# A change to a kernel

A Trainium2 kernel in raw Bass. Each change is traced through the code before it is run; then its result is given, and at the end why.

## The inputs

From the reference program:

~~~python
kernel_name = 'mk_perceiver_d1_seqx_r2_f9faf3'
~~~

The reference program's inputs, by name, type and shape:

~~~text
x: float32 [16, 64, 512]
ctx_1024: float32 [16, 512, 512]
L0_xattn_Wq: float32 [512, 1024]
L0_xattn_bq: float32 [1024]
L0_xattn_Wk: float32 [512, 1024]
L0_xattn_bk: float32 [1024]
L0_xattn_Wv: float32 [512, 1024]
L0_xattn_bv: float32 [1024]
L0_xattn_Wo: float32 [1024, 512]
L0_xattn_bo: float32 [512]
L0_xattn_ln_gamma: float32 [512]
L0_xattn_ln_beta: float32 [512]
L0_attn_Wq: float32 [512, 512]
L0_attn_bq: float32 [512]
L0_attn_Wk: float32 [512, 512]
L0_attn_bk: float32 [512]
L0_attn_Wv: float32 [512, 512]
L0_attn_bv: float32 [512]
L0_attn_Wo: float32 [512, 512]
L0_attn_bo: float32 [512]
L0_ffn_W1: float32 [8, 512, 2048]
L0_ffn_b1: float32 [8, 2048]
L0_ffn_W2: float32 [8, 2048, 512]
L0_ffn_b2: float32 [8, 512]
L0_ffn_Wr: float32 [512, 8]
L0_ffn_br: float32 [8]
~~~

## The kernel

This version passes the check below. Parts that the changes do not touch are left out, as marked.

~~~python
from contextlib import ExitStack
import numpy as np
import concourse.bass as bass
from concourse import mybir
F32 = mybir.dt.float32
F32R = mybir.dt.float32r
BF16 = mybir.dt.bfloat16
U32 = mybir.dt.uint32
I32 = mybir.dt.int32
ALU = mybir.AluOpType
ACT = mybir.ActivationFunctionType
AX = mybir.AxisListType.X
KB = 1024
P = 128
def perceiver_block(nc, a, out):
    B, TB, D = 16, 64, 512
    T = B * TB
    NT = T // P
    KD = D // P
# ... lines 20 to 25 left out
    E, HID = 8, 2048
    NI = HID // P
# ... lines 28 to 30 left out
    with ExitStack() as stack:
        base = -(-nc.sbuf_base // 64) * 64
        def place(name, kb, shape, dt=F32):
            return nc.alloc_sbuf_tensor_at(name, shape, dt, offset=base + int(kb * KB))
        psum = stack.enter_context(nc.psum_tensor("psum", [P, 8, 512], F32))
        bank = [psum[:, i, :] for i in range(8)]
        small_at = [0]
        def small(name, shape, dt=F32):
# ... lines 39 to 49 stand in the diff
        mv = small("mv", [P, NT, 2])
        rstd = small("rstd", [P, NT])
        nmr = small("nmr", [P, NT])
        bst = small("bst", [P, 4, 6])
        mv2 = small("mv2", [P, 4, 2])
        rstd2 = small("rstd2", [P, 4, 2])
        mhalf = small("mhalf", [P, 2])
        smn, ssum, srec = (small(n, [P, 3]) for n in ("smn", "ssum", "srec"))
# ... lines 58 to 66 stand in the diff
        Wv = [place(f"Wv{i}", c0 + 64 + 16 * i, [P, KD, HV], F32R) for i in range(2)]
        o = c0 + 108
# ... lines 69 to 80 left out
        x1 = place("x1", c0 + 32, [P, NT, D])
# ... lines 82 to 88 left out
        Wa = [[place(f"Wa{w}{i}", o + 16 + 16 * w + 8 * i, [P, KD, D], F32R) for i in range(2)] for w in range(4)]
        s0 = c0 + 48
# ... lines 91 to 97 stand in the diff
        qk = [place(f"qk{w}", s0 + 22 + 2 * w, [P, D]) for w in range(2)]
        rtmp = [place(f"rtmp{w}", s0 + 26 + 2 * w, [P, D]) for w in range(2)]
# ... lines 100 to 103 left out
        PT2 = [place(f"PT2{r}", s0 + 42 + 2 * r, [P, D]) for r in range(2)]
        s2 = o + 80
# ... lines 106 to 128 stand in the diff
        slots = [(kb, kb + 4) for kb in ([o + 16 + 8 * i for i in range(6)] + [o, o + 8, s0, s0 + 28, s0 + 36])]
        slots += [(kb, kb + 4) for kb in (o + 64, o + 72, s0 + 8, s0 + 20)]
        slots.append((s0 + 44, c0 + 44))
        Wh = [[place(f"Wh{n}{i}", kb[i], [P, 1024], F32R) for i in range(2)] for n, kb in enumerate(slots)]
# ... lines 133 to 135 left out
        def sem(name):
            return stack.enter_context(nc.semaphore(name))
# ... lines 138 to 147 left out
        w12 = a["W12"]
        L_WQ, L_CTX0, L_WV, L_WK, L_CTX, L_WO, L_WA, L_E = 0, 4, 6, 10, 14, 44, 48, 56
        raw_of = [n % 3 for n in range(L_E + 10)] + [n % 4 for n in range(2 * E * NI - 10)]
        raw_turn = [raw_of[:n].count(r) for n, r in enumerate(raw_of)]
        def ctx_load(b, c):
# ... lines 153 to 160 stand in the diff
        split_hi = sem("split_hi")
        split_done = [sem(f"split_done{r}") for r in range(4)]
        x_stats, x_pow, x_normal, bq_scaled = sem("x_stats"), sem("x_pow"), sem("x_normal"), sem("bq_scaled")
# ... lines 164 to 172 left out
        c_psum, c_sum, ya_stat, ya_pow, c_norm = (sem(n) for n in ("c_psum", "c_sum", "ya_stat", "ya_pow", "c_norm"))
        x1_done, x1_stat, x1_pow, x1_shift = (sem(n) for n in ("x1_done", "x1_stat", "x1_pow", "x1_shift"))
        nx_done, nxT_psum, nxT_hi, nxT_lo = (sem(n) for n in ("nx_done", "nxT_psum", "nxT_hi", "nxT_lo"))
        d_vectors_in, r_in, router_zero = (sem(n) for n in ("d_vectors_in", "r_in", "router_zero"))
        qkv_psum, qk_done, rope_sin, rope_cos, rope_done = (sem(n) for n in ("qkv_psum", "qk_done", "rope_sin", "rope_cos", "rope_done"))
        v2_done = sem("v2_done")
        qkT_psum, qT2_done, kT2_done = sem("qkT_psum"), sem("qT2_done"), sem("kT2_done")
# ... lines 180 to 196 stand in the diff
        def turned_at(i):
# ... lines 198 to 205 stand in the diff
                dst = raw[r][:] if len(src.shape) == 2 else raw[r][:].rearrange("p (a b) -> p a b", a=src.shape[1])
                if raw_turn[n]:
                    sp.wait_ge(split_done[r], raw_turn[n])
                sp.dma_start(dst, src).then_inc(raw_loaded[r], 16)
            sp.dma_start(ident[:], a["ident"]).then_inc(ident_in, 16)
            for h in range(4):
                sp.dma_start(xs[:, 2 * h:2 * h + 2, :], x_in[:, 2 * h:2 * h + 2, :]).then_inc(x_loaded[h], 16)
                if h < 3:
# ... lines 214 to 221 stand in the diff
                    fetch(ctx_load(b, c), a["ctxT"][b, :, 2 * c:2 * c + 2, :])
            fetch_ctx(0)
            for first, src in ((L_WV, "Wv"), (L_WK, "Wk")):
                for k in range(KD):
# ... lines 226 to 233 stand in the diff
            for dst, name in ((bob, "bo"), (gab, "gamma"), (beb, "beta")):
                sp.dma_start(dst[:], a[name].partition_broadcast(P)).then_inc(c_vectors_in, 16)
# ... lines 236 to 241 left out
            for t in range(NT):
# ... lines 243 to 245 left out
                if t == 1:
                    for v in range(4):
                        sp.dma_start(absb[v][:], a[("abq", "abk", "abv", "abo")[v]].partition_broadcast(P)).then_inc(d_vectors_in, 16)
# ... lines 249 to 281 stand in the diff
                    fetch(w_load(q, i), w12[q, i])
            sp.wait_ge(count_done, 2)
            most = sp.value_load(count[0:1, E:E + 1], min_val=0, max_val=T)
            with sp.If(most > WIDE):
                for q in range(E, 2 * E):
# ... lines 287 to 293 stand in the diff
        SEEDS = 16 * (NT + CH)
        def tensor_program(pe):
# ... lines 296 to 299 left out
            def transposes(dst, srcs):
                for n, s in enumerate(srcs):
                    mm = pe.transpose(dst[:, n * P:(n + 1) * P], s, ident[:])
                return mm
# ... lines 304 to 455 left out
            def d_out(t):
# ... lines 457 to 459 left out
                products(bank[1], split_pairs([pair(o2, slice(None), g) for g in range(4)],
                                              [pair(Wa[3], slice(None), g) for g in range(4)])).then_inc(d_psum, 1)
# ... lines 462 to 490 stand in the diff
                if pair_of == 0:
# ... lines 492 to 503 left out
            def d_weigh(t):
# ... lines 505 to 510 left out
                for g in range(4):
                    for h in range(4):
                        for b2 in range(2):
                            keys = slice(64 * b2, 64 * b2 + 64)
                            at = g * P + 64 * (h % 2)
                            mm = pe.matmul(bank[b2][32 * h:32 * h + 32, g * TB:(g + 1) * TB], vn[t % 2][keys, g * P + 32 * h:g * P + 32 * h + 32],
                                           PT2[h // 2][keys, at:at + TB], start=True, stop=True)
                mm.then_inc(o2_psum, 1)
# ... lines 519 to 526 stand in the diff
                    turn_p(i - 1, 0)
# ... lines 528 to 538 left out
                if d_on(i, 1):
# ... lines 540 to 567 stand in the diff
                    pe.wait_ge(x2_done, NT)
# ... lines 569 to 612 left out
        def vector_program(v):
            def split_lo(n, lo, hi):
                r = raw_of[n]
                src = raw[r][:] if len(lo.shape) == 2 else raw[r][:].rearrange("p (a b) -> p a b", a=lo.shape[1])
                v.wait_ge(split_hi, n + 1)
                v.tensor_tensor(lo, src, hi, ALU.subtract).then_inc(split_done[r], 1)
# ... lines 619 to 775 left out
            def d_share(t, pair_of):
                n = 2 * t + pair_of
                v.wait_ge(s2_exp, n + 1)
                v.reciprocal(rc2[:, pair_of, :], sm2[:, pair_of, :]).then_inc(s2_recip, 1)
# ... lines 780 to 833 stand in the diff
                v.wait_ge(x1_bias, t + 1)
                v.tensor_tensor(x1[:, t, :], bank[1], x1[:, t, :], ALU.add).then_inc(x2_done, 1)
# ... lines 836 to 840 left out
                v.bn_aggr(mv2[:, ring, :], bst[:, ring, :]).then_inc(x2_stat, 1)
                v.wait_ge(x2_stat, 3 * t + 2)
                v.tensor_scalar(rstd2[:, ring, 0:1], mv2[:, ring, 1:2], EPS, None, ALU.add).then_inc(x2_stat, 1)
# ... lines 844 to 862 stand in the diff
                if d_on(i, 1):
# ... lines 864 to 868 left out
                if d_on(i, 2):
# ... lines 870 to 881 stand in the diff
                        v.wait_ge(o2_psum, i - 1)
# ... lines 883 to 913 stand in the diff
                    if i < NI:
                        hi, lo = (x[:, 0:width] for x in hs[n % 3])
                        v.wait_ge(gelu_done, n + 1)
                        if n >= 3:
                            v.wait_ge(y_psum, n - 2)
# ... lines 919 to 934 stand in the diff
                with v.If(rows_of[q] > NARROW):
# ... lines 936 to 948 left out
        def scalar_program(s):
            def split_high(n, hi):
                r = raw_of[n]
                src = raw[r][:] if len(hi.shape) == 2 else raw[r][:].rearrange("p (a b) -> p a b", a=hi.shape[1])
                s.wait_ge(raw_loaded[r], 16 * (raw_turn[n] + 1))
                s.activation(hi, src, ACT.Copy).then_inc(split_hi, 1)
# ... lines 955 to 1075 left out
            def slot_left(i):
                if i < 6:
                    s.wait_ge(qkv_psum, 3 * (NT - 1) + i // 2 + 1)
                elif i < 8:
                    s.wait_ge(c_psum, NT)
                elif i == 8:
                    s.wait_ge(x1_bias, NT)
                    s.wait_ge(v2_done, NT)
                elif i == 9:
                    s.wait_ge(rope_done, 2 * NT)
                    s.wait_ge(s2_psum, 2 * NT)
                    s.wait_ge(o2_psum, NT)
                elif i == 10:
                    s.wait_ge(s2_psum, 2 * NT)
# ... lines 1090 to 1109 stand in the diff
                if t:
                    s.wait_ge(p2T_psum, n - 1)
                    s.wait_ge(s2_recip, n - 1)
                for j in range(8):
                    act = s.activation(P2[pair_of][:, j, :], bank[5 + pair_of][:, j * TB:(j + 1) * TB], ACT.Exp, bias=nm2[:, pair_of, j:j + 1],
                                       scale=SCALE2, accum_out=sm2[:, pair_of, j:j + 1])
                act.then_inc(s2_exp, 1)
            def turned_p(t, pair_of):
                s.wait_ge(p2T_psum, 2 * t + pair_of + 1)
# ... lines 1119 to 1136 stand in the diff
                if d_on(i, 2):
# ... lines 1138 to 1142 left out
                if d_on(i, 1):
                    t = i - 1
                    s.wait_ge(o2_psum, t + 1)
                    if t:
# ... lines 1147 to 1153 stand in the diff
                        s.wait_ge(s2_psum, 2 * i)
                    s.activation(qT2[:], bank[3].rearrange("p (g q) -> p g q", g=4), ACT.Copy).then_inc(qT2_done, 1)
# ... lines 1156 to 1165 stand in the diff
                    s.wait_ge(h_psum, NI * (q - 1))
                elif c == 0:
                    s.wait_ge(qkv_psum, 3 * NT)
                s.wait_ge(xgT_psum, CH * q + c + 1)
                s.activation(xgT[q % 2][0][:, :, c * P:(c + 1) * P], src, ACT.Copy).then_inc(xgT_hi, 1)
            def split_next(q, i):
# ... lines 1172 to 1187 stand in the diff
                    col = (q % E) * NI + i
                    s.wait_ge(h_psum, n + 1)
# ... lines 1190 to 1215 stand in the diff
                with s.If(rows_of[q] > NARROW):
# ... lines 1217 to 1229 left out
        def gpsimd_program(g):
            def split_lo(n, lo, hi):
                r = raw_of[n]
                src = raw[r][:] if len(lo.shape) == 2 else raw[r][:].rearrange("p (a b) -> p a b", a=lo.shape[1])
                g.wait_ge(split_hi, n + 1)
                g.tensor_tensor(lo, src, hi, ALU.subtract).then_inc(split_done[r], 1)
# ... lines 1236 to 1266 left out
            for t in range(NT + 2):
# ... lines 1268 to 1274 left out
                if t + 1 < NT:
# ... lines 1276 to 1342 stand in the diff
                with g.If(rows_of[q] > NARROW):
# ... lines 1344 to 1346 left out
                        job(q, MIDDLE, q + 1 < E)
# ... lines 1348 to 1354 stand in the diff
        block.sync(sync_program)
# ... lines 1356 to 1359 left out
def rope_tables():
# ... lines 1361 to 1371 left out
    sin[:, 0::2] *= -1
# ... lines 1373 to 1391 stand in the diff
    from concourse.bass_utils import run_bass_kernel_spmd
    g = {k: np.asarray(v) for k, v in inputs.items()}
    E, D, HID = g["L0_ffn_W1"].shape
# ... lines 1395 to 1419 left out
~~~

## The check

Each version is built for the chip and then run in the instruction-level simulator with its race detector on. The run must end, and the outputs must be finite and agree with the reference within bounds. A version can fail by a data race, a semaphore race, a deadlock, NaN or inf, wrong values, a read of memory that it has not written, or a refusal by the build. The simulator fills memory that was never written with NaN and refuses most reads of bytes that still belong to an earlier tile.

## Change 1, to the kernel above

~~~diff
--- before.py
+++ after.py
@@ -39,11 +39,10 @@
             kb = small_at[0]
             n = int(np.prod(shape[1:])) * (2 if dt == BF16 else 4)
             small_at[0] += -(-n // 32) / 32
-            assert small_at[0] <= 3
+            assert small_at[0] <= 3.375
             return place(name, kb, shape, dt)
         ident = small("ident", [P, P])
         b1c = small("b1c", [P, E * NI])
-        wT = small("wT", [E, P])
         bqc = small("bqc", [P, NJ])
         bqs = small("bqs", [P, NJ])
         bkc = small("bkc", [P, NJ])
@@ -58,9 +57,17 @@
         mx2, nm2, sm2, rc2 = (small(n, [P, 2, 8]) for n in ("mx2", "nm2", "sm2", "rc2"))
         brb = small("brb", [P, E])
         rt = small("rt", [P, 6, E])
+        best = small("best", [P, E], U32)
+        gap, gap_exp, both_exp = (small(n, [P, 1]) for n in ("gap", "gap_exp", "both_exp"))
+        rank_of = small("rank_of", [P, 2])
+        slot = small("slot", [P, NT, 2], U32)
+        count = small("count", [P, 16], I32)
+        expert_of, row_of = small("expert_of", [P, E]), small("row_of", [P, 1])
+        before = small("before", [P, P], BF16)
+        ones = small("ones", [P, P], BF16)
         maskb = small("maskb", [P, NT, E], BF16)
         maskc = small("maskc", [P, NT, E], BF16)
-        c0 = 3
+        c0 = 3.375
         QO = place("QO", c0, [P, NJ, T])
         raw = [place(f"raw{i}", c0 + 96 + 4 * i if i < 3 else c0 + 40, [P, 1024]) for i in range(4)]
         Wk = [place(f"Wk{i}", c0 + 32 + 16 * i, [P, KD, HV], F32R) for i in range(2)]
@@ -91,7 +98,6 @@
         absb = [place(f"absb{w}", s0 + 2 * w, [P, D]) for w in range(4)]
         cosb = place("cosb", s0 + 8, [P, D])
         sinb = place("sinb", s0 + 10, [P, D])
-        nx2 = place("nx2", s0 + 12, [P, D])
         wrp = place("wrp", s0 + 14, [P, KD, P])
         r0 = s0 + 16
         x2c = place("x2c", s0 + 20, [P, KD, P])
@@ -106,23 +112,14 @@
         o2 = [place(f"o2{i}", s2 + 10 + 2 * i, [P, 4, P], F32R) for i in range(2)]
         NARROW, MIDDLE, WIDE = 256, 384, 512
         CH = WIDE // P
-        SLOTS = E * T
-        table = nc.dram_tensor("route_table", (2 * SLOTS, 2), U32).ap()
-        x2n_dram = nc.dram_tensor("x2n_rows", (T + CH * P, D), F32).ap()
-        before = place("before", r0, [P, P], BF16)
-        ones = place("ones", r0 + 0.25, [P, P], BF16)
-        entry = place("entry", r0 + 0.5, [P, NT, E, 2], U32)
-        entry_w = entry[:].bitcast(F32)
-        slot = place("slot", r0 + 1, [P, NT, E], U32)
-        tab = place("tab", r0 + 1.25, [P, E, T // P, 2], U32)
-        slot_base = place("slot_base", r0 + 2, [P, NT, E])
-        spare = place("spare", r0 + 2.25, [P, NT, E])
-        count = place("count", r0 + 1.75 + 2 / 32, [P, 16], I32)
-        rank_i = place("rank_i", r0 + 1.75 + 4 / 32, [P, E], I32)
-        rank_lo = place("rank_lo", r0 + 1.75 + 5 / 32, [P, E], I32)
-        rank_hi = place("rank_hi", r0 + 1.75 + 6 / 32, [P, E], I32)
-        slot_f = place("slot_f", r0 + 1.75 + 7 / 32, [P, E])
-        b2s = place("b2s", s0 + 46, [E, D])
+        SLOTS, ROW, META = E * T, D + 8, 5
+        lists = nc.dram_tensor("expert_rows", (SLOTS, ROW), F32).ap()
+        nx2 = [place(f"nx2{r}", o + 80 + 2.0625 * r, [P, ROW]) for r in range(3)]
+        meta = small("meta", [P, 2, CH, META])
+        share = small("share", [P, 2, CH, 2])
+        weight = small("weight", [P, 2, CH])
+        row_at = small("row_at", [P, 2, CH], U32)
+        b2b = [place(f"b2b{r}", r0 + 2 * r, [P, D]) for r in range(2)]
         xgT = [[place(f"xgT{r}{i}", c0 + 16 * r + 8 * i, [P, KD, WIDE], F32R) for i in range(2)] for r in range(2)]
         xg = [place(f"xg{c}", c0 + 32 + 2 * c, [P, D]) for c in range(CH)]
         ys = xg
@@ -153,8 +150,6 @@
             return (L_CTX0 if b == 0 else L_CTX + 2 * (b - 1)) + c
         def w_load(q, i):
             return L_E + q * NI + i
-        def lo_on_vector(q, i):
-            return q > 0 or i >= 8 or i % 3 == 2
         mhalf_set, ident_in, columns_in = sem("mhalf_set"), sem("ident_in"), sem("columns_in")
         x_loaded = [sem(f"x_loaded{h}") for h in range(4)]
         raw_loaded = [sem(f"raw_loaded{r}") for r in range(4)]
@@ -180,17 +175,17 @@
         s2_psum, s2_max, s2_exp, s2_recip, p2_done = (sem(n) for n in ("s2_psum", "s2_max", "s2_exp", "s2_recip", "p2_done"))
         p2T_psum, p2T_done, o2_psum, o2_hi, o2_lo = (sem(n) for n in ("p2T_psum", "p2T_done", "o2_psum", "o2_hi", "o2_lo"))
         x1_bias, d_psum, x2_done, x2_stat, x2_pow = (sem(n) for n in ("x1_bias", "d_psum", "x2_done", "x2_stat", "x2_pow"))
-        e_norm, x2n_stored, x2T_psum, x2T_done, lg_psum = (sem(n) for n in ("e_norm", "x2n_stored", "x2T_psum", "x2T_done", "lg_psum"))
-        route_step, route_exp, seen, rank_psum, slot_step = (sem(n) for n in ("route_step", "route_exp", "seen", "rank_psum", "slot_step"))
-        wT_psum, wT_done, seed_psum, acc_done, out_seeded = (sem(n) for n in ("wT_psum", "wT_done", "seed_psum", "acc_done", "out_seeded"))
+        e_norm, pad_zero, x2T_psum, x2T_done, lg_psum = (sem(n) for n in ("e_norm", "pad_zero", "x2T_psum", "x2T_done", "lg_psum"))
+        route_step, route_exp, seen, rank_psum, rank_done, slot_step = (sem(n) for n in ("route_step", "route_exp", "seen", "rank_psum", "rank_done", "slot_step"))
+        rows_sent = [sem(f"rows_sent{r}") for r in range(3)]
+        out_seeded = sem("out_seeded")
         spares_in, e_in, count_psum, count_done = sem("spares_in"), sem("e_in"), sem("count_psum"), sem("count_done")
-        listed = [sem(f"listed{e_}") for e_ in range(E)]
-        gathered = sem("gathered")
+        rows_in = [sem(f"rows_in{c}") for c in range(CH)]
+        meta_in, b2_in, weight_step, ys_bias = (sem(n) for n in ("meta_in", "b2_in", "weight_step", "ys_bias"))
         xgT_psum, xgT_hi, xgT_lo = sem("xgT_psum"), sem("xgT_hi"), sem("xgT_lo")
         h_psum, gelu_done, h_hi, h_lo = sem("h_psum"), sem("gelu_done"), sem("h_hi"), sem("h_lo")
         y_psum, y_done, out_added, scattered = sem("y_psum"), sem("y_done"), sem("out_added"), sem("scattered")
         out_wide = [sem(f"out_wide{q}") for q in range(2 * E)]
-        LISTED = 16 * NT
         LAG = 2
         def chunk_share(width, c):
             return {NARROW: (2, 2), MIDDLE: (2, 1, 1), WIDE: (1, 1, 1, 1)}[width][c]
@@ -198,8 +193,8 @@
             return {7: 0, 9: 1, 11: 2, 13: 3}.get(i)
         def d_on(i, k):
             return 0 <= i - k < NT
-        def ahead(i):
-            return range(4 * (i - NT), 4 * (i - NT) + 4) if NT <= i < NT + 2 else ()
+        def sent(t):
+            return 32 * (t // 3 + 1)
         def sync_program(sp):
             def fetch(n, src):
                 r = raw_of[n]
@@ -214,8 +209,6 @@
                     fetch(L_WQ + h, a["Wq"][h * P:(h + 1) * P, :])
             for dst, name in ((bqc, "bq"), (bkc, "bk"), (b1c, "b1")):
                 sp.dma_start(dst[:], a[name]).then_inc(columns_in, 16)
-            sp.dma_start(table[0:SLOTS, :].rearrange("(p c) two -> p (c two)", p=P), a["table0"]).then_inc(spares_in, 16)
-            sp.dma_start(x2n_dram[T:T + CH * P, :], a["x"][0:CH * P, :]).then_inc(spares_in, 16)
             fetch(L_WQ + 3, a["Wq"][3 * P:4 * P, :])
             def fetch_ctx(b):
                 for c in range(2):
@@ -226,8 +219,10 @@
                     fetch(first + k, a[src][k * P:(k + 1) * P, :])
             sp.wait_ge(q_psum, 2 * NJ)
             sp.dma_start(bvb[:], a["bv"].partition_broadcast(P)).then_inc(bv_in, 16)
-            for b in range(1, B):
-                fetch_ctx(b)
+            for b in range(B):
+                if b:
+                    fetch_ctx(b)
+                sp.dma_start(lists[b * WIDE:(b + 1) * WIDE, :], a["spare_rows"]).then_inc(spares_in, 16)
             for c in range(4):
                 fetch(L_WO + c, wo_in[:, 2 * c:2 * c + 2, :])
             sp.wait_ge(o_psum, NS)
@@ -249,33 +244,22 @@
                     sp.dma_start(cosb[:], a["cos"]).then_inc(d_vectors_in, 16)
                     sp.dma_start(sinb[:], a["sin"]).then_inc(d_vectors_in, 16)
                     sp.dma_start(brb[:], a["br"].partition_broadcast(P)).then_inc(r_in, 16)
+                    for dst, name in ((before, "before"), (ones, "ones"), (expert_of, "expert_of"), (row_of, "row_of")):
+                        sp.dma_start(dst[:], a[name]).then_inc(e_in, 16)
                     sp.wait_ge(router_zero, 1)
                     sp.dma_start(wrp[:, :, 0:E], a["Wr"].rearrange("(k p) e -> p k e", p=P)).then_inc(r_in, 16)
                 if t + 1 < NT:
                     residual(t + 1)
             for i in range(3):
                 fetch(w_load(0, i), w12[0, i])
-            for i in range(NT + 2):
-                if i == 1:
-                    sp.wait_ge(x1_done, NT)
-                    sp.wait_ge(c_psum, NT)
-                    sp.wait_ge(nxT_psum, NT)
-                    for dst, name in ((b2s, "b2"), (before, "before"), (ones, "ones"), (entry, "entry"), (slot_base, "slot_base"), (spare, "spare")):
-                        sp.dma_start(dst[:], a[name]).then_inc(e_in, 16)
-                if d_on(i, 3):
-                    store_seed(sp, i - 3)
-                for n in ahead(i)[0:2]:
-                    fetch(w_load(0, n + 3), w12[0, n + 3])
-                if d_on(i, 2):
-                    t = i - 2
-                    sp.wait_ge(e_norm, t + 1)
-                    sp.dma_start(x2n_dram[t * P:(t + 1) * P, :], nx2[:]).then_inc(x2n_stored, 16)
-                for n in ahead(i)[2:4]:
-                    fetch(w_load(0, n + 3), w12[0, n + 3])
+            for t in range(NT - 1):
+                store_seed(sp, t)
+            fetch(w_load(0, 3), w12[0, 3])
             store_seed(sp, NT - 1)
-            for i in range(11, NI):
+            for i in range(4, NI):
                 if i == 13:
                     sp.wait_ge(out_seeded, SEEDS)
+                    sp.wait_ge(e_norm, NT)
                 fetch(w_load(0, i), w12[0, i])
             for q in range(1, E):
                 for i in range(NI):
@@ -287,7 +271,7 @@
                     for i in range(NI):
                         fetch(w_load(q, i), w12[q - E, i])
         def store_seed(sp, t):
-            sp.wait_ge(acc_done, t + 1)
+            sp.wait_ge(x2_done, t + 1)
             sp.dma_start(out[t * P:(t + 1) * P, :], x1[:, t, :]).then_inc(out_seeded, 16)
             if t < CH:
                 sp.dma_start(out[T + t * P:T + (t + 1) * P, :], x1[:, t, :]).then_inc(out_seeded, 16)
@@ -462,29 +446,20 @@
             def turn_x2(t):
                 pe.wait_ge(e_norm, t + 1)
                 if t:
-                    pe.wait_ge(acc_done, t)
-                transposes(bank[7], [nx2[:, k * P:(k + 1) * P] for k in range(KD)]).then_inc(x2T_psum, 1)
+                    pe.wait_ge(slot_step, 3 * t)
+                transposes(bank[7], [nx2[t % 3][:, k * P:(k + 1) * P] for k in range(KD)]).then_inc(x2T_psum, 1)
             def logits(t):
                 if t == 0:
                     pe.wait_ge(r_in, 32)
                 pe.wait_ge(x2T_done, t + 1)
                 products(bank[7][:, 0:P], [(x2c[:, k, :], wrp[:, k, :]) for k in range(KD)]).then_inc(lg_psum, 1)
-            def seed_turn(t):
-                pe.wait_ge(route_step, 9 * t + 9)
-                pe.wait_ge(slot_step, 7 * t + 1)
-                if t == NT - 1:
-                    pe.wait_ge(count_done, 2)
-                pe.transpose(bank[7][0:E, 0:P], entry_w[:, t, :, 1], ident[:]).then_inc(wT_psum, 1)
             def rank(t):
                 if t == 0:
-                    pe.wait_ge(e_in, 96)
-                pe.wait_ge(route_step, 9 * t + 5)
+                    pe.wait_ge(e_in, 64)
+                pe.wait_ge(route_step, 11 * t + 8)
                 pe.wait_ge(seen, t + 1)
                 pe.matmul(bank[7][:, 256:256 + E], before[:], maskb[:, t, :], start=True, stop=False)
                 pe.matmul(bank[7][:, 256:256 + E], ones[:], maskc[:, t, :], start=False, stop=True).then_inc(rank_psum, 1)
-            def seed(t):
-                pe.wait_ge(wT_done, t + 1)
-                pe.matmul(bank[7], wT[:], b2s[:], start=True, stop=True).then_inc(seed_psum, 1)
             def turn_p(t, pair_of):
                 flat = P2[pair_of][:].rearrange("p j k -> p (j k)")
                 pe.wait_ge(p2_done, 2 * t + pair_of + 1)
@@ -519,8 +494,6 @@
             for i in range(NT + 2):
                 if 0 < i < NT:
                     project(i, 0)
-                if d_on(i, 3):
-                    seed(i - 3)
                 if 0 < i < NT:
                     project(i, 1)
                 if d_on(i, 1):
@@ -540,28 +513,24 @@
                     d_out(i - 1)
                 if d_on(i, 0):
                     d_scores(i)
-                if d_on(i, 2) and i - 2 < NT - 1:
+                if d_on(i, 2):
                     rank(i - 2)
-                    seed_turn(i - 2)
-            rank(NT - 1)
             for n, m in enumerate((maskb, maskc)):
                 mm = pe.matmul(bank[7][:, 272:272 + E], ones[:], m[:, NT - 1, :], start=n == 0, stop=n == 1)
             mm.then_inc(count_psum, 1)
-            seed_turn(NT - 1)
-            seed(NT - 1)
             def turn_rows(q, c):
-                if c == 0:
-                    pe.wait_ge(gathered, 16 * CH * (q + 1))
+                pe.wait_ge(rows_in[c], 16 * (q + 1))
                 if q or c:
                     pe.wait_ge(xgT_lo, CH * q + c)
                 else:
-                    pe.wait_ge(acc_done, NT)
+                    pe.wait_ge(count_done, 2)
+                    pe.wait_ge(slot_step, 3 * NT)
                 transposes(bank[7], [xg[c][:, k * P:(k + 1) * P] for k in range(KD)]).then_inc(xgT_psum, 1)
             def up(q, i, width):
                 n = NI * q + i
                 loaded(w_load(q, i))
                 if i == 0:
-                    pe.wait_ge(xgT_lo, CH * (q + 1))
+                    pe.wait_ge(xgT_lo, CH * q + width // P)
                 if n >= 3:
                     pe.wait_ge(gelu_done, n - 2)
                 elif n == 0:
@@ -780,54 +749,50 @@
                 v.wait_ge(s2_recip, n + 1)
                 v.tensor_tensor(P2[pair_of][:], P2[pair_of][:], wide(rc2[:, pair_of, :]), ALU.mult).then_inc(p2_done, 1)
             def route(t):
-                lg, top, ex, mk, sm, ng = (rt[:, i, :] for i in range(6))
-                first = 9 * t
+                lg, top, chosen = rt[:, 0, :], rt[:, 1, :], rt[:, 2:4, :]
+                tail = nx2[t % 3][:, D:D + META]
+                first = 11 * t
                 v.wait_ge(lg_psum, t + 1)
                 if t:
                     v.wait_ge(route_step, first)
+                    v.wait_ge(slot_step, 3 * t)
                 else:
                     v.wait_ge(r_in, 32)
-                    v.wait_ge(e_in, 96)
+                    v.wait_ge(e_in, 64)
+                    v.wait_ge(pad_zero, 3)
                 v.tensor_tensor(lg, bank[7][:, 0:E], brb[:], ALU.add).then_inc(route_step, 1)
                 v.wait_ge(route_step, first + 1)
                 v.max(top, lg).then_inc(route_step, 1)
                 v.wait_ge(route_step, first + 2)
-                v.tensor_scalar(ng[:, 0:1], top[:, 0:1], -1.0, None, ALU.mult).then_inc(route_step, 1)
-                v.tensor_scalar(mk, lg, top[:, 1:2], None, ALU.is_ge).then_inc(route_step, 1)
+                v.tensor_tensor(gap[:], top[:, 1:2], top[:, 0:1], ALU.subtract).then_inc(route_step, 1)
+                v.max_index(best[:], top, lg).then_inc(route_step, 1)
                 v.wait_ge(route_step, first + 4)
-                v.tensor_copy(maskb[:, t, :], mk).then_inc(route_step, 1)
+                v.tensor_copy(tail[:, 1:3], best[:, 0:2]).then_inc(route_step, 1)
+                v.wait_ge(route_step, first + 5)
+                for k in range(2):
+                    v.tensor_scalar(chosen[:, k, :], expert_of[:], tail[:, 1 + k:2 + k], None, ALU.is_equal).then_inc(route_step, 1)
+                v.wait_ge(route_step, first + 7)
+                v.tensor_tensor(maskb[:, t, :], chosen[:, 0, :], chosen[:, 1, :], ALU.add).then_inc(route_step, 1)
+                v.tensor_scalar(tail[:, 0:1], row_of[:], float(t * P), None, ALU.add).then_inc(route_step, 1)
                 v.wait_ge(route_exp, t + 1)
-                v.tensor_tensor(ex, ex, mk, ALU.mult).then_inc(route_step, 1)
-                v.wait_ge(route_step, first + 6)
-                v.tensor_reduce(sm[:, 0:1], ex, AX, ALU.add).then_inc(route_step, 1)
-                v.wait_ge(route_step, first + 7)
-                v.reciprocal(sm[:, 1:2], sm[:, 0:1]).then_inc(route_step, 1)
-                v.wait_ge(route_step, first + 8)
-                v.tensor_scalar(entry_w[:, t, :, 1], ex, sm[:, 1:2], None, ALU.mult).then_inc(route_step, 1)
-            def take_rank(t):
+                v.tensor_scalar(both_exp[:], gap_exp[:], 1.0, None, ALU.add).then_inc(route_step, 1)
+                v.wait_ge(route_step, first + 10)
+                v.reciprocal(tail[:, 3:4], both_exp[:]).then_inc(route_step, 1)
+            def list_rows(t):
+                chosen, picked = rt[:, 2:4, :], rt[:, 4:6, :]
+                tail = nx2[t % 3][:, D:D + META]
+                first = 3 * t
+                v.wait_ge(route_step, 11 * t + 11)
+                v.tensor_tensor(tail[:, 4:5], gap_exp[:], tail[:, 3:4], ALU.mult).then_inc(slot_step, 1)
                 v.wait_ge(rank_psum, t + 1)
-                if t:
-                    v.wait_ge(slot_step, 7 * t)
-                v.tensor_copy(rank_i[:], bank[7][:, 256:256 + E]).then_inc(slot_step, 1)
-            def list_rows(t):
-                first = 7 * t
+                v.tensor_tensor(picked, chosen, bank[7][:, 256:256 + E].unsqueeze(1).to_broadcast([P, 2, E]), ALU.mult).then_inc(slot_step, 1)
+                v.wait_ge(slot_step, first + 2)
+                v.tensor_reduce(rank_of[:], picked, AX, ALU.add).then_inc(rank_done, 1)
+                v.wait_ge(rank_done, t + 1)
+                v.scalar_tensor_tensor(slot[:, t, :], tail[:, 1:3], float(T), rank_of[:], ALU.mult, ALU.add).then_inc(slot_step, 1)
                 if t + 1 < NT:
                     v.wait_ge(seen, t + 1)
                     v.tensor_tensor(maskc[:, t + 1, :], maskc[:, t, :], maskb[:, t, :], ALU.add).then_inc(seen, 1)
-                v.wait_ge(slot_step, first + 1)
-                v.tensor_scalar(rank_lo[:], rank_i[:], P - 1, 3, ALU.bitwise_and, ALU.logical_shift_left).then_inc(slot_step, 1)
-                v.tensor_scalar(rank_hi[:], rank_i[:], 7, None, ALU.logical_shift_right).then_inc(slot_step, 1)
-                v.wait_ge(slot_step, first + 3)
-                v.tensor_tensor(slot_f[:], rank_lo[:], rank_hi[:], ALU.add).then_inc(slot_step, 1)
-                v.wait_ge(slot_step, first + 4)
-                v.tensor_tensor(slot_f[:], slot_f[:], slot_base[:, t, :], ALU.add).then_inc(slot_step, 1)
-                v.wait_ge(slot_step, first + 5)
-                v.tensor_tensor(slot_f[:], slot_f[:], maskb[:, t, :], ALU.mult).then_inc(slot_step, 1)
-                v.wait_ge(slot_step, first + 6)
-                v.tensor_tensor(slot[:, t, :], slot_f[:], spare[:, t, :], ALU.add).then_inc(slot_step, 1)
-            def take_seed(t):
-                v.wait_ge(seed_psum, t + 1)
-                v.tensor_tensor(x1[:, t, :], bank[7], x1[:, t, :], ALU.add).then_inc(acc_done, 1)
             def d_out(t):
                 ring = t % 2
                 v.wait_ge(d_psum, t + 1)
@@ -844,19 +809,17 @@
             def norm_x2(t):
                 ring = t % 2
                 v.wait_ge(x2_pow, t + 1)
-                if t:
-                    v.wait_ge(x2T_psum, t)
-                    v.wait_ge(x2n_stored, 16 * t)
-                v.tensor_scalar(nx2[:], x1[:, t, :], mv2[:, ring, 0:1], rstd2[:, ring, 0:1], ALU.subtract, ALU.mult).then_inc(e_norm, 1)
+                if t >= 3:
+                    v.wait_ge(x2T_psum, t - 2)
+                    v.wait_ge(rows_sent[t % 3], sent(t - 3))
+                v.tensor_scalar(nx2[t % 3][:, 0:D], x1[:, t, :], mv2[:, ring, 0:1], rstd2[:, ring, 0:1], ALU.subtract, ALU.mult).then_inc(e_norm, 1)
             def o2_low(t):
                 both = psum[:, 0:2, 0:4 * TB].rearrange("p b (g q) -> p g b q", g=4)
                 hi, lo = (x[:].rearrange("p g (b q) -> p g b q", b=2) for x in o2)
                 v.wait_ge(o2_hi, t + 1)
                 v.tensor_tensor(lo, both, hi, ALU.subtract).then_inc(o2_lo, 1)
-            def split_ahead(i, part):
-                for n in ahead(i)[part]:
-                    if lo_on_vector(0, n):
-                        split_lo(w_load(0, n), Wh[n][1][:], Wh[n][0][:])
+            def split_low(q, i):
+                split_lo(w_load(q, i), Wh[i][1][:], Wh[i][0][:])
             for i in range(NT + 2):
                 if d_on(i, 2):
                     d_out(i - 2)
@@ -870,12 +833,12 @@
                     norm_x2(i - 2)
                 if d_on(i, 0):
                     d_rope(i, 0)
-                if d_on(i, 3):
-                    take_seed(i - 3)
+                if i == NT + 1:
+                    split_low(0, 1)
+                    split_low(0, 2)
                 if d_on(i, 0):
                     d_bias(i, 1)
                     d_rope(i, 1)
-                split_ahead(i, slice(0, 1))
                 if d_on(i, 0):
                     v.wait_ge(qkv_psum, 3 * i + 3)
                     if i >= 2:
@@ -883,31 +846,32 @@
                     v.tensor_tensor(vn[i % 2][:], bank[2], absb[2][:], ALU.add).then_inc(v2_done, 1)
                 if d_on(i, 1):
                     o2_low(i - 1)
-                split_ahead(i, slice(1, 2))
                 if d_on(i, 2):
                     route(i - 2)
-                split_ahead(i, slice(2, 3))
+                if i == NT:
+                    split_low(0, 0)
                 if d_on(i, 0):
                     d_max(i, 0)
                     d_max(i, 1)
-                if d_on(i, 2) and i - 2 < NT - 1:
-                    take_rank(i - 2)
+                if i == NT + 1:
+                    v.wait_ge(count_psum, 1)
+                if d_on(i, 2):
                     list_rows(i - 2)
-                split_ahead(i, slice(3, 4))
-            v.wait_ge(count_psum, 1)
-            take_rank(NT - 1)
             v.tensor_copy(count[:, 0:E], bank[7][:, 272:272 + E]).then_inc(count_done, 1)
             v.tensor_reduce(count[:, E:E + 1], bank[7][:, 272:272 + E], AX, ALU.max).then_inc(count_done, 1)
-            list_rows(NT - 1)
-            take_seed(NT - 1)
             def rows_low(q, c):
                 src = bank[7].rearrange("p (k z) -> p k z", k=KD)
                 hi, lo = (x[:, :, c * P:(c + 1) * P] for x in xgT[q % 2])
                 v.wait_ge(xgT_hi, CH * q + c + 1)
                 v.tensor_tensor(lo, src, hi, ALU.subtract).then_inc(xgT_lo, 1)
-            def split_low(q, i):
-                if lo_on_vector(q, i):
-                    split_lo(w_load(q, i), Wh[i][1][:], Wh[i][0][:])
+            def weighted(q, width):
+                v.wait_ge(y_psum, NI * (q + 1))
+                done = CH * q
+                for c in range(width // P):
+                    done += chunk_share(width, c)
+                    v.wait_ge(ys_bias, done)
+                    v.scalar_tensor_tensor(ys[c][:], bank[3 + c], weight[:, q % 2, c:c + 1], ys[c][:], ALU.mult, ALU.add
+                                           ).then_inc(y_done, chunk_share(width, c))
             def job(q, width, more):
                 for i in range(NI + LAG + 1):
                     n = NI * q + i
@@ -919,16 +883,21 @@
                         v.tensor_copy(hi, gl[n % 2][:, 0:width]).then_inc(h_hi, 1)
                         v.wait_ge(h_hi, n + 1)
                         v.tensor_tensor(lo, gl[n % 2][:, 0:width], hi, ALU.subtract).then_inc(h_lo, 1)
+                    if q == 0 and i < 3:
+                        split_low(0, 10 + 2 * i)
+                        split_low(0, 11 + 2 * i)
+                    if i == NI + 1:
+                        weighted(q, width)
                     if more and i >= LAG + 1:
                         split_low(q + 1, i - LAG - 1)
                     if more and turned_at(i) is not None:
                         rows_low(q + 1, turned_at(i))
+            for i in range(3, 8):
+                split_low(0, i)
+            for c in range(CH):
+                rows_low(0, c)
             split_low(0, 8)
             split_low(0, 9)
-            for c in range(CH):
-                rows_low(0, c)
-            for i in range(10, NI):
-                split_low(0, i)
             v.wait_ge(count_done, 2)
             rows_of = [v.value_load(count[0:1, e_:e_ + 1], min_val=0, max_val=T) for e_ in range(E + 1)]
             for q in range(E):
@@ -1090,20 +1059,20 @@
                     s.wait_ge(o2_psum, NT)
                 elif i < 13:
                     s.wait_ge(d_psum, NT)
-                elif i == 15:
-                    s.wait_ge(o2_psum, NT)
-                    s.wait_ge(seed_psum, NT)
-                    s.wait_ge(out_seeded, SEEDS)
-                else:
+                elif i == 13:
+                    s.wait_ge(rope_done, 2 * NT)
                     s.wait_ge(lg_psum, NT)
-                    s.wait_ge(x2T_psum, NT)
-                    s.wait_ge(x2n_stored, 16 * NT)
+                elif i == 14:
                     s.wait_ge(rope_done, 2 * NT)
                     s.wait_ge(qkT_psum, 2 * NT)
-            def split_ahead(i, part):
-                for n in ahead(i)[part]:
-                    slot_left(n)
-                    split_high(w_load(0, n), Wh[n][0][:])
+                    s.wait_ge(lg_psum, NT)
+                else:
+                    s.wait_ge(o2_psum, NT)
+                    s.wait_ge(out_seeded, SEEDS)
+                    s.wait_ge(e_norm, NT)
+            def split_first(i):
+                slot_left(i)
+                split_high(w_load(0, i), Wh[i][0][:])
             def d_exp(t, pair_of):
                 n = 2 * t + pair_of
                 s.wait_ge(s2_max, 2 * n + 2)
@@ -1119,18 +1088,10 @@
                 if t:
                     s.wait_ge(o2_psum, t)
                 s.activation(PT2[pair_of][:], bank[3 + pair_of], ACT.Copy).then_inc(p2T_done, 1)
-            def turned_seed(t):
-                s.wait_ge(wT_psum, t + 1)
-                if t:
-                    s.wait_ge(seed_psum, t)
-                s.activation(wT[:], bank[7][0:E, 0:P], ACT.Copy).then_inc(wT_done, 1)
             for i in range(NT + 2):
-                if d_on(i, 3):
-                    turned_seed(i - 3)
                 if d_on(i, 1):
                     d_exp(i - 1, 0)
                     d_exp(i - 1, 1)
-                split_ahead(i, slice(0, 1))
                 if d_on(i, 1):
                     turned_p(i - 1, 0)
                     turned_p(i - 1, 1)
@@ -1147,7 +1108,11 @@
                         s.wait_ge(d_psum, t)
                     s.activation(o2[0][:].rearrange("p g (b q) -> p g b q", b=2), psum[:, 0:2, 0:4 * TB].rearrange("p b (g q) -> p g b q", g=4),
                                  ACT.Copy).then_inc(o2_hi, 1)
-                split_ahead(i, slice(1, 2))
+                if i == NT:
+                    for n in range(3):
+                        split_first(n)
+                if i == NT + 1:
+                    split_first(3)
                 if d_on(i, 0):
                     s.wait_ge(qkT_psum, 2 * i + 1)
                     if i:
@@ -1156,10 +1121,10 @@
                     s.wait_ge(qkT_psum, 2 * i + 2)
                     s.activation(kT2[:], bank[4].rearrange("p (g q) -> p g q", g=4), ACT.Copy).then_inc(kT2_done, 1)
                 if d_on(i, 2):
-                    s.wait_ge(route_step, 9 * (i - 2) + 3)
-                    s.activation(rt[:, 2, :], rt[:, 0, :], ACT.Exp, bias=rt[:, 5, 0:1]).then_inc(route_exp, 1)
-                split_ahead(i, slice(2, 4))
-            tab_w = tab[:].bitcast(F32)
+                    s.wait_ge(route_step, 11 * (i - 2) + 3)
+                    if i > 2:
+                        s.wait_ge(slot_step, 3 * (i - 3) + 1)
+                    s.activation(gap_exp[:], gap[:], ACT.Exp).then_inc(route_exp, 1)
             def rows_high(q, c):
                 src = bank[7].rearrange("p (k z) -> p k z", k=KD)
                 if c == 0 and q >= 2:
@@ -1172,16 +1137,15 @@
                 if i >= 0:
                     s.wait_ge(y_psum, NI * (q - 1) + i + 1)
                     split_high(w_load(q, i), Wh[i][0][:])
-            def weighted(q, width, more):
-                e_, first = q % E, CH * (q // E)
-                s.wait_ge(listed[e_], LISTED + 16)
+            def weighted_bias(q, width, more):
+                s.wait_ge(weight_step, 4 * (q + 1))
+                s.wait_ge(b2_in, 16 * (q + 1))
                 if more:
                     s.wait_ge(xgT_psum, CH * (q + 2))
                 else:
                     s.wait_ge(scattered, q)
-                s.wait_ge(y_psum, NI * (q + 1))
                 for c in range(width // P):
-                    s.activation(ys[c][:], bank[3 + c], ACT.Copy, scale=tab_w[:, e_, first + c, 1:2]).then_inc(y_done, chunk_share(width, c))
+                    s.activation(ys[c][:], b2b[q % 2][:], ACT.Copy, scale=weight[:, q % 2, c:c + 1]).then_inc(ys_bias, chunk_share(width, c))
             def job(q, width, more):
                 for i in range(NI):
                     n = NI * q + i
@@ -1190,26 +1154,24 @@
                     if n >= 2:
                         s.wait_ge(h_lo, n - 1)
                     s.activation(gl[n % 2][:, 0:width], bank[n % 3][:, 0:width], ACT.Gelu, bias=b1c[:, col:col + 1]).then_inc(gelu_done, 1)
+                    if q == 0 and i < 3:
+                        split_first(10 + 2 * i)
+                        split_first(11 + 2 * i)
                     if more:
                         split_next(q + 1, i - LAG - 1)
                         if turned_at(i) is not None:
                             rows_high(q + 1, turned_at(i))
+                weighted_bias(q, width, more)
                 if more:
                     split_next(q + 1, NI - 3)
-                weighted(q, width, more)
-                if more:
                     split_next(q + 1, NI - 2)
                     split_next(q + 1, NI - 1)
-            def split_first(i):
-                slot_left(i)
-                split_high(w_load(0, i), Wh[i][0][:])
-            turned_seed(NT - 1)
+            for i in range(4, 8):
+                split_first(i)
+            for c in range(CH):
+                rows_high(0, c)
             split_first(8)
             split_first(9)
-            for c in range(CH):
-                rows_high(0, c)
-            for i in range(10, NI):
-                split_first(i)
             s.wait_ge(count_done, 2)
             rows_of = [s.value_load(count[0:1, e_:e_ + 1], min_val=0, max_val=T) for e_ in range(E + 1)]
             for q in range(E):
@@ -1276,67 +1238,70 @@
                     residual(t + 1)
                 if t < NT:
                     power(rstd2[:, t % 2, 0:1], ya_pow, ya_stat, 3 * t + 3)
-            def list_rows(t, experts):
-                g.wait_ge(slot_step, 7 * t + 7)
+            def send_rows(t):
+                g.wait_ge(slot_step, 3 * t + 3)
                 if t == 0:
-                    g.wait_ge(spares_in, 32)
-                for e_ in experts:
-                    g.indirect_dma_start(table, bass.IndirectOffsetOnAxis(slot[:, t, e_:e_ + 1], 0), entry[:, t, e_, :], None
-                                         ).then_inc(listed[e_], 16)
-            def split_ahead(i, part):
-                for n in ahead(i)[part]:
-                    if not lo_on_vector(0, n):
-                        split_lo(w_load(0, n), Wh[n][1][:], Wh[n][0][:])
+                    g.wait_ge(spares_in, 16 * B)
+                for k in range(2):
+                    g.indirect_dma_start(lists, bass.IndirectOffsetOnAxis(slot[:, t, k:k + 1], 0), nx2[t % 3][:], None
+                                         ).then_inc(rows_sent[t % 3], 16)
+            g.wait_ge(x1_done, NT)
+            g.memset(maskc[:, 0, :], 0.0).then_inc(seen, 1)
+            for x in nx2:
+                g.memset(x[:, D + META:ROW], 0.0).then_inc(pad_zero, 1)
             for i in range(NT + 2):
-                if i == 1:
-                    g.wait_ge(x1_done, NT)
-                    g.memset(maskc[:, 0, :], 0.0).then_inc(seen, 1)
+                if i == NT + 1:
+                    send_rows(NT - 2)
                 if d_on(i, 2):
                     power(rstd2[:, (i - 2) % 2, 0:1], x2_pow, x2_stat, 3 * (i - 2) + 3)
-                if d_on(i, 3):
-                    list_rows(i - 3, range(0, E))
+                if d_on(i, 3) and i < NT + 1:
+                    send_rows(i - 3)
                 if d_on(i, 0):
                     if i == 0:
                         g.wait_ge(nxT_lo, NT)
                         g.wait_ge(d_vectors_in, 96)
                     g.tensor_tensor(x1[:, i, :], x1[:, i, :], absb[3][:], ALU.add).then_inc(x1_bias, 1)
-                split_ahead(i, slice(0, 4))
-            def get_list(e_):
-                g.wait_ge(listed[e_], LISTED)
-                g.dma_start(tab[:, e_, :, :].rearrange("p c two -> p (c two)"),
-                            table[T * e_:T * (e_ + 1), :].rearrange("(p c) two -> p (c two)", p=P)).then_inc(listed[e_], 16)
-            def gather(q):
+            send_rows(NT - 1)
+            def fetch_rows(q):
                 e_, first = q % E, CH * (q // E)
-                g.wait_ge(listed[e_], LISTED + 16)
+                at = e_ * T + first * P
                 if q == 0:
-                    g.wait_ge(x2n_stored, 16 * NT)
+                    for t in range(NT - 3, NT):
+                        g.wait_ge(rows_sent[t % 3], sent(t))
                     g.wait_ge(out_seeded, SEEDS)
+                    g.wait_ge(e_norm, NT)
                 else:
                     g.wait_ge(xgT_psum, CH * q)
                 for c in range(CH):
-                    g.indirect_dma_start(xg[c][:], None, x2n_dram, bass.IndirectOffsetOnAxis(tab[:, e_, first + c, 0:1], 0)
-                                         ).then_inc(gathered, 16)
+                    g.dma_start(xg[c][:], lists[at + c * P:at + (c + 1) * P, 0:D]).then_inc(rows_in[c], 16)
+                g.dma_start(meta[:, q % 2, :, :], lists[at:at + WIDE, D:D + META].rearrange("(c p) m -> p c m", p=P)).then_inc(meta_in, 16)
+                g.dma_start(b2b[q % 2][:], a["b2"][e_].partition_broadcast(P)).then_inc(b2_in, 16)
+            def take_weights(q):
+                m, part, first = meta[:, q % 2, :, :], share[:, q % 2, :, :], 4 * q
+                g.wait_ge(meta_in, 16 * (q + 1))
+                g.tensor_scalar(part, m[:, :, 1:3], float(q % E), None, ALU.is_equal).then_inc(weight_step, 1)
+                g.wait_ge(weight_step, first + 1)
+                g.tensor_tensor(part, part, m[:, :, 3:5], ALU.mult).then_inc(weight_step, 1)
+                g.wait_ge(weight_step, first + 2)
+                g.tensor_tensor(weight[:, q % 2, :], part[:, :, 0], part[:, :, 1], ALU.add).then_inc(weight_step, 1)
+                g.tensor_copy(row_at[:, q % 2, :], m[:, :, 0]).then_inc(weight_step, 1)
             def job(q, width, more):
-                e_, first = q % E, CH * (q // E)
                 if more:
-                    gather(q + 1)
+                    fetch_rows(q + 1)
+                take_weights(q)
                 done = CH * q
                 for c in range(width // P):
                     done += chunk_share(width, c)
                     g.wait_ge(y_done, done)
-                    g.indirect_dma_start(out, bass.IndirectOffsetOnAxis(tab[:, e_, first + c, 0:1], 0), ys[c][:], None, compute_op=ALU.add
+                    if c == 0:
+                        g.wait_ge(weight_step, 4 * q + 4)
+                    g.indirect_dma_start(out, bass.IndirectOffsetOnAxis(row_at[:, q % 2, c:c + 1], 0), ys[c][:], None, compute_op=ALU.add
                                          ).then_inc(out_added if c < 2 else out_wide[q], 16)
                 g.wait_ge(out_added, 32 * (q + 1))
                 if width > NARROW:
                     g.wait_ge(out_wide[q], 16 * (width // P - 2))
                 g.sem_inc(scattered, 1)
-            list_rows(NT - 1, range(0, 3))
-            get_list(0)
-            list_rows(NT - 1, range(3, 5))
-            gather(0)
-            list_rows(NT - 1, range(5, E))
-            for e_ in range(1, E):
-                get_list(e_)
+            fetch_rows(0)
             g.wait_ge(count_done, 2)
             rows_of = [g.value_load(count[0:1, e_:e_ + 1], min_val=0, max_val=T) for e_ in range(E + 1)]
             for q in range(E):
@@ -1348,7 +1313,7 @@
                 with g.Else():
                     job(q, NARROW, q + 1 < E)
             with g.If(rows_of[E] > WIDE):
-                gather(E)
+                fetch_rows(E)
                 for q in range(E, 2 * E):
                     job(q, WIDE, q + 1 < 2 * E)
         block = stack.enter_context(nc.Block())
@@ -1373,19 +1338,15 @@
     return np.tile(cos, (1, 16)), np.tile(sin, (1, 16))
 def routing_tables():
     bf16 = mybir.dt.np(BF16)
-    row = np.arange(128, dtype=np.uint32)
-    entry = np.zeros((128, 8, 8, 2), np.uint32)
-    entry[:, :, :, 0] = (np.arange(8, dtype=np.uint32)[None, :] * 128 + row[:, None])[:, :, None]
-    spare = 8192 + np.arange(8)[None, None, :] * 1024 + np.arange(8)[None, :, None] * 128 + row[:, None, None]
-    table0 = np.zeros((8, 128, 8, 2), np.uint32)
-    table0[:, :, :, 0] = 1024 + (np.arange(8, dtype=np.uint32) % 4)[None, None, :] * 128 + row[None, :, None]
+    spare_rows = np.zeros((512, 520), np.float32)
+    spare_rows[:, 512] = 1024 + np.arange(512)
+    spare_rows[:, 513:515] = -1
     return {
         "before": np.triu(np.ones((128, 128)), 1).astype(bf16),
         "ones": np.ones((128, 128), bf16),
-        "entry": entry,
-        "spare": spare.astype(np.float32),
-        "slot_base": (np.arange(8)[None, None, :] * 1024 - spare).astype(np.float32),
-        "table0": table0.reshape(128, -1),
+        "expert_of": np.broadcast_to(np.arange(8, dtype=np.float32), (128, 8)),
+        "row_of": np.arange(128, dtype=np.float32)[:, None],
+        "spare_rows": spare_rows,
     }
 def kernel(**inputs):
     import concourse.bacc as bacc
~~~

### Trace

1. The diff in order.
 - Small region: limit 3 to 3.375 KiB, `wT` gone, routing tensors and `meta`, `share`, `weight`, `row_at` added, `c0` = 3.375.
 - `nx2` becomes three rings of 520 columns at `o + 80`; `b2b` at `r0`; DRAM `lists` replaces `table` and `x2n_dram`.
 - Semaphores: `wT_psum`, `wT_done`, `seed_psum`, `acc_done`, `x2n_stored`, `listed`, `gathered` go; `rows_sent`, `rows_in`, `meta_in`, `b2_in`, `weight_step`, `ys_bias`, `pad_zero`, `rank_done` come.
 - Sync: spare rows, constants and seeds move. PE: seed matmuls go, bank 7 waits change.
 - Vector: new `route`, `list_rows`, `weighted`. Scalar: `gap_exp`, `weighted_bias`. GpSimd: `send_rows`, `fetch_rows`, `take_weights`.

2. Does the small region fit? Bytes rounded to 32: ident 512, b1c 512, bqc/bqs/bkc 96 (at NJ ≤ 8), mv 64, rstd and nmr 64, bst 96, mv2/rstd2/mhalf 96, smn/ssum/srec 96, mx2 group 256, brb 32, rt 192, masks 256: 2272. New: best 32, three gaps 96, rank_of 32, slot 64, count 64, expert_of 32, row_of 32, before 256, ones 256, meta 160, share 64, weight 32, row_at 32: 1152. The sum 3424 is below 3456.

3. Does the 384-byte shift overrun SBUF? The last printed tensor, `o2`, ends at c0 + 202 = 205.375 KiB past `base`. `sbuf_base` and the `hs`/`gl` placement are left out, so the full total cannot be formed.

4. Do the `nx2` rings hit neighbours? They span `o+80` to `o+86.15625`; `Wa` ends at `o+80` and `o2` starts at `o+90`. Earlier tenants of that strip are left out; the first writer, the pad memset, follows `g.wait_ge(x1_done, NT)`. Any later `hs`/`gl` there follows `xgT_lo`, which follows `rows_in`, which follows every `rows_sent`.

5. `route(t)` increments `route_step`: lg 1, max 2, gap 3, max_index 4, copy 5, two chosen 7, maskb 8, row id 9, both_exp 10, reciprocal 11. With first = 11t, `rank` waits 11t+8 (maskb) and scalar waits 11t+3 (gap). `max_index` takes eight values and a U32 output. The stale-scalar hazard on same-engine reads, which the Trainium skill's VectorE page warns of, is met by `v.wait_ge(route_step, first + 5)` before `tail` serves as scalar.

6. `list_rows(t)` increments `slot_step` three times; the reduce waits first+2 and the slot computation waits `rank_done` t+1. At t=0, expert 3, rank 5: slot 3·1024+5 = 3077, exact in fp32. `gap_exp` is rewritten only after `slot_step` 3(t−1)+1, its last reader, and `route(t)` waits `slot_step` 3t before reusing `rt`.

7. Bank 7: could PE write while VectorE reads? `turn_x2(t)` waits `slot_step` 3t, after the rank read of t−1; `rank(t)` waits 11t+8, after the lg read. At t = 7 the count matmuls follow rank with no wait, so `list_rows(7)` would collide; `v.wait_ge(count_psum, 1)` stands before it at i = NT+1. `turn_rows(0,0)` waits `count_done` 2 and `slot_step` 24, so it comes behind both kinds of read.

8. Ring reuse: `norm_x2(3)` waits `x2T_psum` 1 and `rows_sent[0]` 32, the two sends of t=0; `norm_x2(7)` waits `rows_sent[1]` 64, for t=1 and t=4. `tail` is written later on the same engine. Pads: `pad_zero` 3 is waited on by route(0), and sends wait on `slot_step`, so nothing unwritten goes out.

9. DRAM `lists`: sixteen stores of 512 rows cover 8192; `send_rows(0)` waits `spares_in` 256. `fetch_rows(0)` waits t=5 (ring 2, 64), t=6 (ring 0, 96), t=7 (ring 1, 64), which are all 16 sends. The full totals are what the skill's DMA page requires of completion semaphores.

10. Could phase D deadlock? `send_rows(NT-2)` now precedes `power` for t=7; it needs `list_rows(6)`, which VectorE issues in iteration NT. Before that VectorE needs `split_low(0,0)`, whose high half scalar makes in iteration NT before its exp. Scalar's `split_first(3)` needs load 59 (raw 2) after split 56; sync issues it after seeds 0 to 6, needing only `x2_done` 7. No cycle appears.

11. Removed waits: `acc_done` guarded x1. The seed now waits `x2_done`, and `xg` and raw 3 over x1 (load 69, i = 13) wait `out_seeded` and `e_norm`, so both readers of x1 are covered. `slot_left(15)` has both too. Slots 13 and 14 lost the `x2T_psum` wait, but `lg_psum` NT follows the transposes. Routing tables at r0 are gone, and `b2b` there is loaded only after all seeds.

12. Weight order in job 0: loads 0 to 9 are split before, 10 to 15 at i = 0, 1, 2 on scalar and VectorE alike, then load (1,0) at i = 3. `split_hi` counts stay monotone. Both engines handle the four row chunks after split 7 and before 8.

13. `ys` is `xg`. Scalar writes w·b2 after `xgT_psum` CH·(q+2), once the rows of q+1 are transposed; the final job waits `scattered` q. `fetch_rows(q+2)` comes after the scatters of q on the same queue with `out_added` and `out_wide` waited on.

14. Does `weighted` stall? VectorE reaches i = 16 needing split (q+1,13), which scalar makes after `weighted_bias(q)`; that needs `take_weights(q)`, `b2_in`, and the q+1 transposes at PE steps 7 to 13. VectorE has already served those with `rows_low`. At i = 17 it waits y_psum 16(q+1), and PE needs only finished h_lo for it. Operands are one PSUM bank, an SBUF `ys` and an SBUF scalar, which is legal.

15. Double buffers: `meta[q%2]` is refetched in job q+1 after `weight_step` 4q+4 was waited on; `b2b`, `weight` and `row_at` after the `y_done` and scatter waits. MIDDLE shares 2,1,1 sum to 4, so the counts agree at every width.

16. Values: spare rows carry expert −1 and zero weights, so they add 0 to out rows 1024 to 1535, unique inside each scatter. Real rows get w·y + w·b2, with w = 1/(1+e^gap) and its complement for the second expert, which is top-two softmax.

17. No printed line yields a fault. The riskiest new access is the bank 7 rank read beside the count matmuls, closed by `v.wait_ge(count_psum, 1)`. What remains is the unseen end of SBUF and the unseen tenants of `o+80`; the forecast is a pass.

Verdict before the run: it passes the check (chance of passing: 77 in 100).

### Result

The version failed with a semaphore race.

~~~text
SemaphoreRace: Pool (I-34768) waits for semaphore $214 meta_in >= 16, which can be met by Pool (I-34637) (incremented it to 16) and also by Pool (I-34765) (incremented it to 32): on hardware the wait may pass after either.
~~~

## Trying a fix

The message names `meta_in` and the wait for 16, which is `take_weights(0)`. `fetch_rows(0)` issues the meta load that brings it to 16. In `job(0, ...)`, the new `fetch_rows(q + 1)` stands before `take_weights(q)`, so the load that brings it to 32 is already in flight at the wait. That increment follows neither the wait nor the increments it counted, and parts of both loads could make up 16. Step 15 checked the buffers, not the counts. `b2_in` is shared in the same way: `weighted_bias(q)` waits for 16(q+1) while `fetch_rows(q + 1)` may have issued its load. Each later load must be issued after the earlier count is complete. Waiting in `fetch_rows` orders the loads on both semaphores at once; moving `take_weights` would order only those on `meta_in`. `rows_in` is already ordered through `xgT_psum`.

~~~diff
--- before.py
+++ after.py
@@ -1273,4 +1273,6 @@
                 else:
                     g.wait_ge(xgT_psum, CH * q)
+                    g.wait_ge(meta_in, 16 * q)
+                    g.wait_ge(b2_in, 16 * q)
                 for c in range(CH):
                     g.dma_start(xg[c][:], lists[at + c * P:at + (c + 1) * P, 0:D]).then_inc(rows_in[c], 16)
~~~

`fetch_rows(q)` now issues its loads only when `meta_in` and `b2_in` both stand at 16q, so their increments follow those that every wait for 16q counts. Both waits depend only on loads already issued by the same queue, so no cycle arises, and no semaphore or space is added. `fetch_rows(E)` follows the same arithmetic. The remaining risk is a second fault in the rewritten expert jobs or in left-out lines that this first report hid. Chance of passing: 77 in 100.

The patched version passed the check.

The run confirms that the patched version passes; it was not run on a chip. The patch cures the fault, though no run tested either wait alone. It orders more than it must: the waits stand before the row loads of q too, where only the last two loads raise these semaphores. "Each later load must be issued after the earlier count is complete" is too strong: a semaphore for each parity would also do.

## Why change 1 failed

The Trainium skill's DMA page gives the rule: when two DMAs in flight share one semaphore, the later one's increments can fill the count meant for the earlier. Before the change, list loads counted on `listed[e_]`, one semaphore per expert, and the b2 load came once, under `e_in`.

A chip can be harmed: on the GpSimd queue each DMA engine posts its own +1, so increments of load 1 can fill the count while part of load 0 is still missing. The DMA page reports such stale reads on trn2 in one test program.

The trace in hindsight. Step 15 tested `meta[q%2]` for buffer reuse by "after `weight_step` 4q+4 was waited on" and `b2b` by the `y_done` and scatter waits. Both hold, but they protect the bytes and not the counter. It never asked what orders two loads that count on one semaphore. Step 14 leaned on `b2_in` with no look at which other load increments it. Step 9 cited the full-count rule for `lists` and never carried it to `meta_in`.

Step 9's count for t=7 is also false: `sent(7)` is 32·(7 // 3 + 1) = 96, not 64, and only 64 + 96 + 96 = 256 makes up the 16 sends; the code's wait is right. The small-region sum of step 2, 3424 bytes, recounts correctly. Step 17's "No printed line yields a fault" is false. The patched version adds only the two waits.

To carry over. When a change prefetches the next job's DMA before the wait for the current one, check each semaphore, not only each buffer: where the wait takes less than the total, a safe order is some wait for the earlier DMA's full count before the later DMA on that semaphore is issued.
